# A change to a kernel

A Trainium2 kernel in raw Bass. Each change is traced through the code before it is run; then its result is given, and at the end why.

## The inputs

From the reference program:

~~~python
kernel_name = 'mk_flamingo_gated_d4_seqx_r4_73cd3e'
~~~

The reference program's inputs, by name, type and shape:

~~~text
x: float32 [16, 128, 256]
ctx_1024: float32 [16, 128, 256]
mask_BxSxS2_ik1: int32 [16, 128, 128]
g_xattn: float32 [4]
g_ffn: float32 [4]
L0_ffn_norm1_w: float32 [256]
L0_ffn_Wq: float32 [256, 256]
L0_ffn_Wk: float32 [256, 64]
L0_ffn_Wv: float32 [256, 64]
L0_ffn_Wo: float32 [256, 256]
L0_ffn_norm2_w: float32 [256]
L0_ffn_router_w: float32 [256, 8]
L0_ffn_router_b: float32 [8]
L0_ffn_W1: float32 [8, 256, 1024]
L0_ffn_b1: float32 [8, 1024]
L0_ffn_W2: float32 [8, 256, 1024]
L0_ffn_b2: float32 [8, 1024]
L0_ffn_W3: float32 [8, 1024, 256]
L0_ffn_b3: float32 [8, 256]
L1_xattn_Wq: float32 [256, 256]
L1_xattn_bq: float32 [256]
L1_xattn_Wk: float32 [256, 256]
L1_xattn_bk: float32 [256]
L1_xattn_Wv: float32 [256, 256]
L1_xattn_bv: float32 [256]
L1_xattn_Wo: float32 [256, 256]
L1_xattn_bo: float32 [256]
L1_ffn_sg_w: float32 [512, 256]
L1_ffn_su_w: float32 [512, 256]
L1_ffn_sd_w: float32 [256, 512]
L1_ffn_router_w: float32 [8, 256]
L1_ffn_routing_bias: float32 [8]
L1_ffn_wg: float32 [8, 512, 256]
L1_ffn_wu: float32 [8, 512, 256]
L1_ffn_wd: float32 [8, 256, 512]
L2_xattn_w_sim: float32 [768]
L2_xattn_b_sim: float32 [1]
L2_xattn_W_qv: float32 [1024, 256]
L2_xattn_b_qv: float32 [256]
L2_ffn_clip_x: float32 [1]
L2_ffn_clip_down: float32 [1]
L2_ffn_w_gate: float32 [704, 256]
L2_ffn_w_up: float32 [704, 256]
L2_ffn_w_down: float32 [256, 704]
L3_xattn_gamma: float32 [256]
L3_xattn_beta: float32 [256]
L3_ffn_Wg: float32 [4, 256]
L3_ffn_bg: float32 [4]
L3_ffn_Wi: float32 [1024, 256]
L3_ffn_Wo: float32 [256, 1024]
L3_ffn_A: float32 [4, 4, 256]
L3_ffn_B: float32 [4, 1024, 4]
~~~

## The kernel

This version passes the check below. Parts that the changes do not touch are left out, as marked.

~~~python
from contextlib import ExitStack
import numpy as np
import concourse.bass as bass
from concourse import mybir
ALU = mybir.AluOpType
ACT = mybir.ActivationFunctionType
AX = mybir.AxisListType.X
F32 = mybir.dt.float32
BF16 = mybir.dt.bfloat16
F32R = mybir.dt.float32r
I32 = mybir.dt.int32
U32 = mybir.dt.uint32
B, S, D = 16, 128, 256
P = 128
KD = D // P
T = B * S
NH, DH = 16, 16
NG = 4
LN_EPS = 1e-5
# ... lines 20 to 24 left out
NB = 8
# ... lines 26 to 28 left out
C_IDENT, C_DECAY, C_COS, C_SIN, C_CAUSAL, C_LESS, C_HEAD, C_IOTA, C_END = (
    0, 128, 256, 384, 512, 640, 768, 776, 792)
# ... lines 31 to 34 left out
    lag = t[None, :] - t[:, None]
# ... lines 36 to 47 left out
class Chain:
    def __init__(self, eng, sem):
        self.eng, self.sem, self.n = eng, sem, 0
    def step(self, ins):
        ins.then_inc(self.sem, 1)
        self.n += 1
    def wait(self):
        self.eng.wait_ge(self.sem, self.n)
def build(nc, I, out):
# ... lines 57 to 59 left out
    def sb_in(ctx, name, shape, dt=F32):
        return ctx.enter_context(nc.sbuf_tensor(name, shape, dt))
# ... lines 62 to 71 left out
    with top:
        X = sb_in(top, "X", [P, B, D])
        Z = sb_in(top, "Z", [P, B, D])
        CONST = sb_in(top, "CONST", [P, C_END])
        IDB = sb_in(top, "IDB", [P, P], BF16)
        GATES = sb_in(top, "GATES", [P, 8])
        STATS = sb_in(top, "STATS", [P, B, 6])
        MV = sb_in(top, "MV", [P, B, 2])
        RSTD = sb_in(top, "RSTD", [P, B])
        SMALL = sb_in(top, "SMALL", [P, 4, B])
        PS = top.enter_context(nc.psum_tensor("PS", [P, NB, BANK], F32))
        XS = nc.dram_tensor("rows_by_expert", (ROUTED * SLOTS, D), F32, kind="Internal").ap()
        YS = nc.dram_tensor("results_by_expert", (ROUTED * SLOTS, D), F32, kind="Internal").ap()
        ZT = None
# ... lines 86 to 89 left out
        IDENT = CONST[:, C_IDENT:C_IDENT + P]
# ... lines 91 to 95 left out
        CTX = sb_in(context, "CTX", [P, B, D])
        CTXT = sb_in(context, "CTXT", [P, KD, T])
        def stats(b, src):
            return nc.vector.bn_stats(STATS[:, b, :], src[:, b, :])
# ... lines 100 to 102 left out
            s_xs, s_gate, s_z0 = sem("x_stats"), sem("gates_done"), sem("zero_made")
# ... lines 104 to 119 left out
                def _(pool):
                    nc.gpsimd.memset(ZERO[:, :], 0.0).then_inc(s_z0, 1)
                @block.scalar
                def _(act):
                    act.wait_ge(s_const, 48)
                    nc.scalar.activation(GATES[:, :], GATES[:, :], ACT.Tanh).then_inc(s_gate, 1)
# ... lines 126 to 146 left out
        def layernorm(tag, rms=False, src=None, have_stats=False, turned=False, loads=()):
            src = X if src is None else src
            s_stats, s_var, s_sd, s_ok, s_zd, s_za, s_tr, s_td, s_ta, s_ld = (
                sem(f"{tag}_{n}") for n in ("stats", "var", "sd", "rstd", "z_dve", "z_act", "turned",
                                            "zt_dve", "zt_act", "loaded"))
# ... lines 152 to 155 left out
                def _(sp):
                    for dst, array in loads:
                        sp.dma_start(dst, array).then_inc(s_ld, 16)
                    if loads:
                        sp.wait_ge(s_ld, 16 * len(loads))
# ... lines 161 to 189 left out
                    def normalise(h):
                        for b in range(h * HB, (h + 1) * HB, 2):
                            nc.vector.tensor_scalar(Z[:, b, :], src[:, b, :], MV[:, b, 0:1], RSTD[:, b:b + 1],
                                                    ALU.subtract, ALU.mult).then_inc(s_zd, 1)
# ... lines 194 to 220 left out
                    def deviation(h):
                        act.wait_ge(s_var, h + 1)
                        nc.scalar.activation(SMALL[:, 1, half(h)], SMALL[:, 0, half(h)], ACT.Sqrt).then_inc(s_sd, 1)
# ... lines 224 to 246 left out
            s_tr, s_even, s_odd, s_ld = (sem(f"{tag}_{n}") for n in ("turned", "out_dve", "out_act", "loaded"))
# ... lines 248 to 251 left out
                def _(sp):
                    for tile, array in loads:
                        sp.dma_start(tile, array).then_inc(s_ld, 16)
                    if loads:
                        sp.wait_ge(s_ld, 16 * len(loads))
                @block.tensor
                def _(pe):
                    for i in range(pairs):
                        turn_pair(i, src, ident).then_inc(s_tr, 1)
                @block.vector
                def _(dve):
                    for i in range(0, pairs, 2):
                        dve.wait_ge(s_tr, i + 1)
                        nc.vector.tensor_copy(pair_target(dst, i), pair_bank(i, src.dtype)).then_inc(s_even, 1)
                @block.scalar
                def _(act):
                    for i in range(1, pairs, 2):
                        act.wait_ge(s_tr, i + 1)
                        nc.scalar.copy(pair_target(dst, i), pair_bank(i, src.dtype)).then_inc(s_odd, 1)
        def project(tag, W, sources, jobs_of, ones=None, loads=(), combine=None):
# ... lines 272 to 279 left out
                def _(sp):
                    for tile, array in loads:
                        sp.dma_start(tile, array).then_inc(s_ld, 16)
# ... lines 283 to 310 left out
                def _(act):
                    run = empties(act, "act", s_act)
                    for n in range(BLOCKS):
                        run(n)
# ... lines 315 to 331 left out
        def cols_job(src, at, dst, c, n, bias=None):
# ... lines 333 to 338 left out
        def values_job(src, at, V, heads, n, r, bias=None):
# ... lines 340 to 366 left out
                        def x_stats(j):
                            dve.wait_ge(s_x, j + 1)
                            for b in (2 * j, 2 * j + 1):
                                stats(b, X).then_inc(s_st, 1)
# ... lines 371 to 467 left out
                        def largest(h):
                            dve.wait_ge(s_s, h + 1)
                            nc.vector.tensor_reduce(NM[:, h % ER, :], both(h), AX, ALU.max, negate=True).then_inc(s_max, 1)
# ... lines 471 to 596 left out
                                def _(pe):
                                    for i in range(B // 2):
                                        pe.wait_ge(s_xr, 2 * (i // (B // 4) + 1))
                                        turn_pair(i, XR, IDENT).then_inc(s_tr, 1)
# ... lines 601 to 616 left out
        def rows_out(tag, W, srcT, empty, then, K=KD):
# ... lines 618 to 630 left out
                def _(dve):
                    for j in range(B):
                        dve.wait_ge(s_full, j + 1)
                        empty(j, PS[:, j % NB, :]).then_inc(s_empty, 1)
# ... lines 635 to 690 left out
                def _(pool):
                    pool.wait_ge(s_gb, 1)
                    for b in range(B):
                        nc.gpsimd.tensor_tensor(X[:, b, :], X[:, b, :], BIAS, ALU.add).then_inc(s_xb, 1)
                @block.vector
                def _(dve):
                    def x_stats(b):
                        dve.wait_ge(s_x, b + 1)
                        stats(b, X).then_inc(s_st, 1)
# ... lines 700 to 760 left out
                    def _(pool):
                        nc.gpsimd.iota(IOTA_T[:, :], pattern=[[1, expert_tiles]], base=0, channel_multiplier=0,
                                       allow_small_or_imprecise_dtypes=True).then_inc(s_iota, 1)
                        nc.gpsimd.memset(ONES[:, :], 1.0).then_inc(s_iota, 1)
# ... lines 765 to 895 left out
        def expert_tiles(tag, weights):
# ... lines 897 to 906 left out
            with ExitStack() as c:
                UH = sb_in(c, f"{tag}_UH", [P, RING, KD, 2, P], F32R)
                UL = sb_in(c, f"{tag}_UL", [P, RING, KD, 2, P], F32R)
                DH = sb_in(c, f"{tag}_DH", [P, RING, D], F32R)
# ... lines 911 to 1183 left out
            def x_stats(self, dve, b):
                dve.wait_ge(self.s_used, 2 * b + 2)
                stats(b, X).then_inc(self.s_st, 1)
# ... lines 1187 to 1199 left out
        def l0_moe():
# ... lines 1201 to 1203 left out
            with ExitStack() as c1:
                TE = sb_in(c1, "l0m_TE", [P, ROUTED], I32)
# ... lines 1206 to 1231 left out
                        def _(pe):
                            for i in range(B // 2):
                                pe.wait_ge(s_n, 2 * i + 2)
                                turn_pair(i, XN, IDENT).then_inc(s_tr, 1)
# ... lines 1236 to 1251 left out
                        def _(sp):
                            weights.first_tiles(sp)
                        @block.gpsimd
                        def _(pool):
                            scatter(pool, XN, SLOT, s_sc)
                        @block.vector
                        def _(dve):
                            nc.vector.scalar_tensor_tensor(out=X[:, :, :], in0=Z[:, :, :], scalar=GATES[:, 4:5],
                                                           in1=X[:, :, :], op0=ALU.mult, op1=ALU.add).then_inc(s_xh, 1)
# ... lines 1261 to 1264 left out
        def l1_moe():
            with ExitStack() as c:
                W12 = sb_in(c, "l1m_W12", [P, 2, B])
                SLOT = sb_in(c, "l1m_SLOT", [P, 2, B], U32)
                TE = sb_in(c, "l1m_TE", [P, ROUTED], I32)
# ... lines 1270 to 1289 left out
        class SharedExpert:
# ... lines 1291 to 1294 left out
            def run(self, tag, lo, hi, split=None, on_sp=None, on_pool=None, combine=None):
                UH, UL, DH, DL = self.UH, self.UL, self.DH, self.DL
# ... lines 1297 to 1316 left out
                        def _(sp):
                            if on_sp is not None:
                                on_sp(sp)
                        @block.gpsimd
                        def _(pool):
                            if on_pool is not None:
                                on_pool(pool)
# ... lines 1324 to 1440 left out
        def rows_softmax(tag, QT, extra_col, E, NMAX, mask=None, scale=1.0):
            with ExitStack() as c:
                RS = sb_in(c, f"{tag}_RS", [P, 2, B])
                LG = sb_in(c, f"{tag}_LG", [P, 4, S]) if mask else None
                s_s, s_max, s_exp, s_u, s_rec, s_e, s_m = (
                    sem(f"{tag}_{n}") for n in ("scores", "max", "exp", "extra", "recip", "softmax", "masked"))
                W = S + (1 if extra_col else 0)
                with nc.Block() as block:
                    @block.tensor
                    def _(pe):
                        for b in range(B):
                            if b >= 4:
                                pe.wait_ge(s_exp, b - 3)
                            tok = slice(b * S, (b + 1) * S)
# ... lines 1455 to 1461 left out
                            ins.then_inc(s_s, 1)
                    @block.vector
                    def _(dve):
                        for b in range(B):
                            dve.wait_ge(s_s, b + 1)
# ... lines 1467 to 1469 left out
                            if mask:
                                if b >= 4:
                                    dve.wait_ge(s_exp, b - 3)
# ... lines 1473 to 1479 left out
                            nc.vector.tensor_reduce(NMAX[:, b:b + 1], logits, AX, ALU.max,
                                                    negate=True).then_inc(s_max, 1)
                        dve.wait_ge(s_exp, B)
                        nc.vector.reciprocal(RS[:, 1, :], RS[:, 0, :]).then_inc(s_rec, 1)
                        dve.wait_ge(s_rec, 1)
# ... lines 1485 to 1489 left out
                    def _(act):
                        for b in range(B):
                            act.wait_ge(s_max, b + 1)
                            src = LG[:, b % 4, :] if mask else PS[:, b % 4, 0:S]
                            nc.scalar.activation(E[:, b, :], src, ACT.Exp, bias=NMAX[:, b:b + 1],
                                                 accum_out=RS[:, 0, b:b + 1]).then_inc(s_exp, 1)
        def turn_squares(tag, E, ET):
            s_tr, s_ev = sem(f"{tag}_turned"), sem(f"{tag}_copied")
            with nc.Block() as block:
                @block.tensor
                def _(pe):
                    for b in range(B):
                        ins = nc.tensor.transpose(PS[:, b // 4, (b % 4) * S:(b % 4 + 1) * S], E[:, b, :], IDENT)
                        if b % 4 == 3:
                            ins.then_inc(s_tr, 1)
                def copies(eng, par, copy):
                    for n in range(par, B // 4, 2):
                        eng.wait_ge(s_tr, n + 1)
                        copy(ET[:, 4 * n:4 * n + 4, :], PS[:, n, :].rearrange("p (b s) -> p b s", b=4)).then_inc(s_ev, 1)
                @block.vector
                def _(dve):
                    copies(dve, 0, nc.vector.tensor_copy)
# ... lines 1512 to 1659 stand in the diff
                def tmp(n, src):
                    return TMPQ[0:src.shape[0], n % 2, 0:src.shape[1]]
                @block.scalar
                def _(act):
                    for n, (src, ix) in enumerate(parts):
                        if n >= 2:
                            act.wait_ge(s_q, n - 1)
                        nc.scalar.activation(tmp(n, src), src, ACT.Identity, scale=inv_of(ix),
                                             bias=RND[0:src.shape[0], 0:1]).then_inc(s_r, 1)
                @block.vector
                def _(dve):
                    for n, (src, ix) in enumerate(parts):
                        dve.wait_ge(s_r, n + 1)
# ... lines 1673 to 1675 left out
                        nc.vector.tensor_scalar(dst_of(ix), tmp(n, src), -ROUND, None, ALU.add).then_inc(s_q, 1)
        def global_scale(tag, PM, OUT, clip):
            s_ar, s_st = sem(f"{tag}_largest"), sem(f"{tag}_steps")
            with nc.Block() as block:
                @block.gpsimd
                def _(pool):
                    nc.gpsimd.partition_all_reduce(OUT[:, 2:3], PM, P, bass.bass_isa.ReduceOp.max).then_inc(s_ar, 1)
# ... lines 1683 to 1690 left out
        def l2_ffn():
            FF = 704
            NC6 = -(-FF // P)
            rows_of = lambda ch: min(P, FF - ch * P)
            with ExitStack() as c:
# ... lines 1696 to 1701 left out
                FS = sb_in(c, "l2f_FS", [P, 2 * NC6])
# ... lines 1703 to 1708 left out
                with ExitStack() as c2:
# ... lines 1710 to 1718 left out
                    with nc.Block() as block:
                        @block.gpsimd
                        def _(pool):
                            nc.gpsimd.memset(ONES[:, :], 1.0).then_inc(s_one, 1)
                            nc.gpsimd.memset(RND[:, :], ROUND).then_inc(s_one, 1)
                        @block.scalar
                        def _(act):
                            nc.scalar.activation(CL[:, :], CL[:, :], ACT.Exp, scale=-1.0).then_inc(s_cl, 1)
# ... lines 1727 to 1762 left out
                    s_t, s_ev, s_dg, s_sd, s_fs = (sem(f"l2f_{n}") for n in ("w_turned", "w_copied", "diag", "sd", "fs"))
# ... lines 1764 to 1810 left out
                s_g, s_s, s_h, s_m, s_0 = (sem(f"l2f_{n}") for n in ("up", "silu", "hidden", "largest", "cleared"))
# ... lines 1812 to 1874 left out
                    def _(pool):
                        for b in range(B):
                            pool.wait_ge(s_t2, b + 1)
                            nc.gpsimd.tensor_tensor(X[:, b, :], X[:, b, :], T2(b), ALU.add).then_inc(s_x, 1)
# ... lines 1879 to 1929 left out
                    def _(act):
                        for b in range(B):
                            act.wait_ge(s_f, b + 1)
                            nc.scalar.copy(Y[:, b, :], PS[:, b % NB, 0:D]).then_inc(s_y, 1)
                    @block.vector
                    def _(dve):
                        for b in range(B):
                            dve.wait_ge(s_y, b + 1)
                            stats(b, Y).then_inc(s_ys, 1)
# ... lines 1939 to 1950 left out
                    def _(dve):
                        finish(dve, nc.vector, s_a, ON_POOL, B)
                    @block.gpsimd
                    def _(pool):
                        finish(pool, nc.gpsimd, s_b, 0, ON_POOL)
        def l3_ffn():
            FF, E4, RK = 1024, 4, 4
            NF = FF // P
            with ExitStack() as c:
# ... lines 1960 to 1966 left out
                with ExitStack() as c2:
                    WI = sb_in(c2, "l3f_WI", [P, KD, FF])
                    WO = sb_in(c2, "l3f_WO", [P, NF, D])
# ... lines 1970 to 2108 left out
                with nc.Block() as block:
                    @block.tensor
                    def _(pe):
# ... lines 2112 to 2125 left out
                        def second(u):
                            n, f = units[u]
                            pe.wait_ge(s_h1, u + 1)
                            nc.tensor.matmul(PS[:, u % 4, :], BMS[:, f * P:(f + 1) * P],
                                             LT[:, 1, n * BANK:(n + 1) * BANK], start=False, stop=True,
                                             skip_group_check=True).then_inc(s_p2, 1)
                        def down(u):
# ... lines 2133 to 2137 left out
                            for r in range(R):
                                for p, (h, w) in enumerate(((HH, WOH), (HH, WOL), (HL, WOH))):
                                    ins = nc.tensor.matmul(rows_bank(n, r), h[:, u % RING, r * P:(r + 1) * P],
                                                           w[:, f, :], start=(f == 0 and r % 2 == 0 and p == 0),
                                                           stop=(f == NF - 1 and r % 2 == 1 and p == 2),
                                                           skip_group_check=True)
# ... lines 2144 to 2216 left out
        def store():
            s_out = sem("out_stored")
            with nc.Block() as block:
                @block.sync
                def _(sp):
                    sp.dma_start(out.rearrange("b s d -> s b d"), X[:, :, :]).then_inc(s_out, 16)
                    sp.wait_ge(s_out, 16)
# ... lines 2224 to 2226 left out
        for n, steps in enumerate(layers):
# ... lines 2228 to 2234 left out
def kernel(**inputs):
# ... lines 2236 to 2242 left out
    arrays = {
# ... lines 2244 to 2259 left out
        e, _, _, ff = w.shape
        return w.reshape(e, KD, P, 2, ff).transpose(0, 2, 1, 3, 4)
    def down(w):
        e, ff, _ = w.shape
        return w.reshape(e, ff // P, P, D).transpose(0, 2, 1, 3)
    arrays["norm2_rows"] = rows(a["L0_ffn_norm2_w"])
    arrays["L0_ffn_router_w"] = a["L0_ffn_router_w"]
    arrays["l0_rb_rows"] = rows(a["L0_ffn_router_b"])
    arrays["l0_up"] = up(a["L0_ffn_W1"], a["L0_ffn_W2"])
    arrays["l0_down"] = down(a["L0_ffn_W3"])
    arrays["l0_b12"] = _np.stack([a["L0_ffn_b1"], a["L0_ffn_b2"]], 1).reshape(8, 2, 8, P).transpose(0, 3, 1, 2)
    arrays["l0_b3_rows"] = _np.broadcast_to(a["L0_ffn_b3"][:, None, :], (8, P, D))
    t = lambda w: w.transpose(0, 2, 1)
    arrays["l1_up"] = up(t(a["L1_ffn_wg"]), t(a["L1_ffn_wu"]))
    arrays["l1_down"] = down(t(a["L1_ffn_wd"]))
    arrays["l1_shared_up"] = up(a["L1_ffn_sg_w"].T[None], a["L1_ffn_su_w"].T[None])[0]
    arrays["l1_shared_down"] = down(a["L1_ffn_sd_w"].T[None])[0]
# ... lines 2277 to 2282 stand in the diff
    arrays["l2_clip_rows"] = rows(_np.concatenate([a["L2_ffn_clip_x"], a["L2_ffn_clip_down"]]))
    wrap = lambda w: _np.concatenate([w, w[:-w.shape[0] % P]], 0)
    arrays["l2_up_rows"] = _np.concatenate([wrap(a["L2_ffn_w_gate"]), wrap(a["L2_ffn_w_up"])], 0)
    arrays["L2_ffn_w_down"] = a["L2_ffn_w_down"]
    arrays["mask"] = a["mask_BxSxS2_ik1"]
    arrays["l3_gb_rows"] = _np.stack([rows(a["L3_xattn_gamma"]), rows(a["L3_xattn_beta"])], axis=1)
    arrays["l3_ga"] = _np.concatenate([a["L3_ffn_Wg"].T, a["L3_ffn_A"].reshape(16, D).T], axis=1)
    arrays["l3_bm"] = _np.pad(_np.stack([a["L3_ffn_B"].transpose(0, 2, 1).reshape(16, 1024)] * 3),
                              ((0, 0), (0, 16), (0, 0))).reshape(96, 1024)[:80]
    arrays["l3_bg_rows"] = rows(a["L3_ffn_bg"])
    arrays["l3_wi_t"] = a["L3_ffn_Wi"].T
    arrays["l3_wo_t"] = a["L3_ffn_Wo"].T
# ... lines 2295 to 2306 left out
~~~

## The check

Each version is built for the chip and then run in the instruction-level simulator with its race detector on. The run must end, and the outputs must be finite and agree with the reference within bounds. A version can fail by a data race, a semaphore race, a deadlock, NaN or inf, wrong values, a read of memory that it has not written, or a refusal by the build. The simulator fills memory that was never written with NaN and refuses most reads of bytes that still belong to an earlier tile.

## Change 1, to the kernel above

~~~diff
--- before.py
+++ after.py
@@ -1512,148 +1512,327 @@
                 @block.scalar
                 def _(act):
                     copies(act, 1, nc.scalar.copy)
+        def row_scales(c, s_var, lo, hi):
+            for b in range(lo, hi):
+                c.step(nc.vector.bn_aggr(MV[:, b, :], STATS[:, b, :]))
+            c.wait()
+            nc.vector.tensor_scalar(SMALL[:, 0, lo:hi], MV[:, lo:hi, 1], LN_EPS, None, ALU.add).then_inc(s_var, 1)
+        def row_factors(dve, c, s_sd, nth, s_ok, lo, hi):
+            dve.wait_ge(s_sd, nth)
+            c.step(nc.vector.reciprocal(RSTD[:, lo:hi], SMALL[:, 1, lo:hi]))
+            c.wait()
+            nc.vector.scalar_tensor_tensor(out=SMALL[:, 2, lo:hi], in0=MV[:, lo:hi, 0], scalar=-1.0,
+                                           in1=RSTD[:, lo:hi], op0=ALU.mult, op1=ALU.mult).then_inc(s_ok, 1)
         def l2_attention():
+            HEAD = 4
+            LAG = 10
+            GROUP = 4
             with ExitStack() as c:
                 new_zt(c)
                 WC = sb_in(c, "l2a_WC", [P, 3, KD])
+                W1 = sb_in(c, "l2a_W1", [P, KD, GROUP, GROUP])
                 BS = sb_in(c, "l2a_BS", [P, 1])
                 WQ = sb_in(c, "l2a_WQ", [P, 4 * KD, D])
                 BQ = sb_in(c, "l2a_BQ", [P, D])
                 ZW = sb_in(c, "l2a_ZW", [P, KD, T])
                 E = sb_in(c, "l2a_E", [P, B, S])
                 ET = sb_in(c, "l2a_ET", [P, B, S])
-                QH = sb_in(c, "l2a_QH", [P, KD, T])
                 CQ = sb_in(c, "l2a_CQ", [P, KD, T])
+                CW = sb_in(c, "l2a_CW", [P, B, D])
+                WB = sb_in(c, "l2a_WB", [P, 4, KD, D])
                 NM = sb_in(c, "l2a_NM", [P, B])
-                U = sb_in(c, "l2a_U", [P, B])
-                MF = sb_in(c, "l2a_MF", [P, 2, B])
-                BT = sb_in(c, "l2a_BT", [B, S])
-                BR = sb_in(c, "l2a_BR", [B, 4])
+                RS = sb_in(c, "l2a_RS", [P, 2, B])
+                MF = sb_in(c, "l2a_MF", [P, B])
+                BT = sb_in(c, "l2a_BT", [GROUP, 2, S])
+                BR = sb_in(c, "l2a_BR", [GROUP, B // GROUP, 4])
                 BA = sb_in(c, "l2a_BA", [P, B])
                 HC = sb_in(c, "l2a_HC", [P, KD, B])
-                layernorm("l2a_ln", have_stats=True, turned=True, loads=[
-                    (WC[:, :, :], I["l2_wsim_cols"]), (BS[:, :], I["l2_bsim_rows"]), (BQ[:, :], I["l2_bqv_rows"]),
-                    (WQ[:, :, :], I["L2_xattn_W_qv"].rearrange("(k p) n -> p k n", p=P))])
-                s_zw = sem("l2a_zw")
+                names_ = ("loaded", "steps", "var", "sd", "rstd", "z_dve", "z_act", "ctx_w", "ctx_w_copied", "turned",
+                          "zt", "zw", "scores", "max", "exp", "recip", "scaled", "e_turned", "et", "hq", "cq",
+                          "best", "best_turned", "best_max", "best_exp", "best_recip", "best_scaled", "batt_turned", "batt",
+                          "bar", "hc", "wb", "out", "x", "gated_bias", "xb", "stats")
+                (s_ld, s_st, s_var, s_sd, s_ok, s_zd, s_za, s_g, s_gc, s_tr, s_zt, s_zw, s_s, s_max, s_exp, s_rec,
+                 s_sc, s_etr, s_et, s_hq, s_cq, s_mf, s_mt, s_bm, s_be, s_brec, s_bs, s_bt, s_ba, s_bar, s_hc, s_wb,
+                 s_o, s_x, s_gb, s_xb, s_xst) = (sem(f"l2a_{n}") for n in names_)
+                tok = lambda b: slice(b * S, (b + 1) * S)
+                zbank = lambda b: PS[:, b % 2, 0:KD * S].rearrange("p (k s) -> p k s", k=KD)
+                sbank = PS[:, 2, 0:S]
+                small = PS[:, 3, :]
+                ebank = PS[:, 4, 0:S]
+                hbank = PS[:, 5, 0:KD * S].rearrange("p (k s) -> p k s", k=KD)
+                obank = lambda b: PS[:, 6 + b % 2, 0:D]
+                STEPS = B + LAG + 1
+                at_step = lambda t, lag: (t - lag) // GROUP if t >= lag and (t - lag) % GROUP == 0 and (t - lag) // GROUP < B // GROUP else None
+                def normalised(eng, b):
+                    eng.wait_ge(s_za if b % 2 else s_zd, b // 2 + 1)
                 with nc.Block() as block:
+                    @block.sync
+                    def _(sp):
+                        for tile, array in ((WC[:, :, :], I["l2_wsim_cols"]), (W1[:, :, :, :], I["l2_w1_columns"]),
+                                            (BS[:, :], I["l2_bsim_rows"]), (BQ[:, :], I["l2_bqv_rows"]),
+                                            (WQ[:, :, :], I["L2_xattn_W_qv"].rearrange("(k p) n -> p k n", p=P))):
+                            sp.dma_start(tile, array).then_inc(s_ld, 16)
+                    @block.tensor
+                    def _(pe):
+                        def context_product(b):
+                            if b >= 2:
+                                pe.wait_ge(s_gc, b - 1)
+                            for k in range(KD):
+                                ins = nc.tensor.matmul(obank(b), CTXT[:, k, tok(b)], WQ[:, KD + k, :],
+                                                       start=(k == 0), stop=(k == KD - 1))
+                            ins.then_inc(s_g, 1)
+                        def turn(b):
+                            normalised(pe, b)
+                            if b >= 2:
+                                pe.wait_ge(s_zt, b - 1)
+                            for k in range(KD):
+                                ins = nc.tensor.transpose(zbank(b)[:, k, :], Z[:, b, k * P:(k + 1) * P], IDENT)
+                            ins.then_inc(s_tr, 1)
+                        def scores(b):
+                            pe.wait_ge(s_zw, 2 * b + 2)
+                            if b >= 1:
+                                pe.wait_ge(s_exp, b)
+                            for k in range(KD):
+                                ins = nc.tensor.matmul(sbank, ZW[:, k, tok(b)], CTXT[:, k, tok(b)],
+                                                       start=(k == 0), stop=(k == KD - 1))
+                            ins.then_inc(s_s, 1)
+                        def turn_e(b):
+                            pe.wait_ge(s_sc, b + 1)
+                            if b >= 1:
+                                pe.wait_ge(s_et, b)
+                            nc.tensor.transpose(ebank, E[:, b, :], IDENT).then_inc(s_etr, 1)
+                        def queries(b):
+                            pe.wait_ge(s_et, b + 1)
+                            if b >= 1:
+                                pe.wait_ge(s_cq, b)
+                            for k in range(KD):
+                                ins = nc.tensor.matmul(hbank[:, k, :], CTX[:, b, k * P:(k + 1) * P], ET[:, b, :],
+                                                       start=True, stop=True, skip_group_check=True)
+                            ins.then_inc(s_hq, 1)
+                        def best_rows(g):
+                            pe.wait_ge(s_mf, g + 1)
+                            pe.wait_ge(s_zt, GROUP * (g + 1))
+                            if g >= 1:
+                                pe.wait_ge(s_hc, g)
+                            nc.tensor.matmul(small[0:GROUP, 0:S], MF[:, GROUP * g:GROUP * (g + 1)], IDENT,
+                                             start=True, stop=False)
+                            for j in range(GROUP):
+                                for k in range(KD):
+                                    ins = nc.tensor.matmul(small[0:GROUP, 0:S], W1[:, k, j, :], ZT[:, k, tok(GROUP * g + j)],
+                                                           start=False, stop=(j == GROUP - 1 and k == KD - 1))
+                            ins.then_inc(s_mt, 1)
+                        def turn_batt(g):
+                            pe.wait_ge(s_bs, g + 1)
+                            nc.tensor.transpose(small[:, 0:GROUP], BT[:, g % 2, :],
+                                                CONST[0:GROUP, C_IDENT:C_IDENT + GROUP]).then_inc(s_bt, 1)
+                        def context_mean(g):
+                            pe.wait_ge(s_ba, g + 1)
+                            for j in range(GROUP):
+                                b = GROUP * g + j
+                                for k in range(KD):
+                                    ins = nc.tensor.matmul(small[:, k * GROUP + j:k * GROUP + j + 1],
+                                                           Z[:, b, k * P:(k + 1) * P], BA[:, b:b + 1],
+                                                           start=True, stop=True, skip_group_check=True)
+                            ins.then_inc(s_bar, 1)
+                        def out_rows(b):
+                            pe.wait_ge(s_gc, B)
+                            if b >= 2:
+                                pe.wait_ge(s_x, b - 1)
+                            pe.wait_ge(s_cq, b + 1)
+                            for k in range(KD):
+                                nc.tensor.matmul(obank(b), CQ[:, k, tok(b)], WQ[:, 2 * KD + k, :],
+                                                 start=(k == 0), stop=False)
+                            nc.tensor.matmul(obank(b), ET[:, b, :], CW[:, b, :], start=False, stop=False)
+                            pe.wait_ge(s_wb, KD * (b + 1))
+                            for k in range(KD):
+                                ins = nc.tensor.matmul(obank(b), ZT[:, k, tok(b)], WB[:, b % 4, k, :],
+                                                       start=False, stop=(k == KD - 1))
+                            ins.then_inc(s_o, 1)
+                        pe.wait_ge(s_ld, 80)
+                        made = 0
+                        for n in range(2):
+                            context_product(made)
+                            made += 1
+                        for t in range(STEPS):
+                            if t < B:
+                                turn(t)
+                            for n in range(2):
+                                if made < B:
+                                    context_product(made)
+                                    made += 1
+                            if 1 <= t <= B:
+                                scores(t - 1)
+                            if at_step(t, GROUP + 1) is not None:
+                                best_rows(at_step(t, GROUP + 1))
+                            if at_step(t, GROUP + 3) is not None:
+                                turn_batt(at_step(t, GROUP + 3))
+                            if at_step(t, GROUP + 4) is not None:
+                                context_mean(at_step(t, GROUP + 4))
+                            if 3 <= t < B + 3:
+                                turn_e(t - 3)
+                            if 4 <= t < B + 4:
+                                queries(t - 4)
+                            if LAG <= t < B + LAG:
+                                out_rows(t - LAG)
+                    @block.gpsimd
+                    def _(pool):
+                        def bias(b):
+                            if b == 0:
+                                pool.wait_ge(s_gb, 1)
+                            normalised(pool, b)
+                            nc.gpsimd.tensor_tensor(X[:, b, :], X[:, b, :], BQ[:, :], ALU.add).then_inc(s_xb, 1)
+                        def weights(b):
+                            pool.wait_ge(s_hc, b // GROUP + 1)
+                            if b >= 4:
+                                pool.wait_ge(s_o, b - 3)
+                            for k in range(KD):
+                                nc.gpsimd.tensor_scalar(WB[:, b % 4, k, :], WQ[:, 3 * KD + k, :], HC[:, k, b:b + 1], None,
+                                                        ALU.mult).then_inc(s_st, 1)
+                            for k in range(KD):
+                                pool.wait_ge(s_st, KD * b + k + 1)
+                                nc.gpsimd.tensor_tensor(WB[:, b % 4, k, :], WB[:, b % 4, k, :], WQ[:, k, :],
+                                                        ALU.add).then_inc(s_wb, 1)
+                        for t in range(B + GROUP + 4):
+                            if t < B:
+                                bias(t)
+                            if t >= GROUP + 4:
+                                weights(t - GROUP - 4)
+                    @block.scalar
+                    def _(act):
+                        def deviation(n, lo, hi):
+                            act.wait_ge(s_var, n)
+                            nc.scalar.activation(SMALL[:, 1, lo:hi], SMALL[:, 0, lo:hi], ACT.Sqrt).then_inc(s_sd, 1)
+                        def normalise(b):
+                            act.wait_ge(s_ok, 1 if b < HEAD else 2)
+                            nc.scalar.activation(Z[:, b, :], X[:, b, :], ACT.Identity, bias=SMALL[:, 2, b:b + 1],
+                                                 scale=RSTD[:, b:b + 1]).then_inc(s_za, 1)
+                        def weighted(b):
+                            act.wait_ge(s_zt, b + 1)
+                            for k in range(KD):
+                                nc.scalar.activation(ZW[:, k, tok(b)], ZT[:, k, tok(b)], ACT.Identity,
+                                                     bias=WC[:, 1, k:k + 1], scale=WC[:, 2, k:k + 1]).then_inc(s_zw, 1)
+                        def exponential(b):
+                            act.wait_ge(s_max, b + 1)
+                            nc.scalar.activation(E[:, b, :], sbank, ACT.Exp, bias=NM[:, b:b + 1],
+                                                 accum_out=RS[:, 0, b:b + 1]).then_inc(s_exp, 1)
+                        def scale(b):
+                            act.wait_ge(s_rec, b + 1)
+                            nc.scalar.mul(E[:, b, :], E[:, b, :], RS[:, 1, b:b + 1]).then_inc(s_sc, 1)
+                        def copy_e(b):
+                            act.wait_ge(s_etr, b + 1)
+                            nc.scalar.copy(ET[:, b, :], ebank).then_inc(s_et, 1)
+                        def copy_context(b):
+                            act.wait_ge(s_g, b + 1)
+                            nc.scalar.copy(CW[:, b, :], obank(b)).then_inc(s_gc, 1)
+                        def batt(g):
+                            act.wait_ge(s_bm, g + 1)
+                            if g >= 2:
+                                act.wait_ge(s_bt, g - 1)
+                            nc.scalar.activation(BT[:, g % 2, :], small[0:GROUP, 0:S], ACT.Exp, bias=BR[:, g, 0:1],
+                                                 accum_out=BR[:, g, 1:2]).then_inc(s_be, 1)
+                        act.wait_ge(s_ld, 80)
+                        deviation(1, 0, HEAD)
+                        deviation(2, HEAD, B)
+                        normalise(1)
+                        copy_context(0)
+                        copy_context(1)
+                        copied = 2
+                        for t in range(STEPS):
+                            if t < B:
+                                weighted(t)
+                            if 1 <= t <= B:
+                                exponential(t - 1)
+                            if 2 <= t < B + 2:
+                                scale(t - 2)
+                            if 3 <= t < B + 3:
+                                copy_e(t - 3)
+                            if at_step(t, GROUP + 1) is not None:
+                                batt(at_step(t, GROUP + 1))
+                            if t % 2 and t + 2 < B:
+                                normalise(t + 2)
+                            for n in range(2):
+                                if copied < B:
+                                    copy_context(copied)
+                                    copied += 1
                     @block.vector
                     def _(dve):
-                        nc.vector.tensor_scalar(ZW[:, 0, :], ZT[:, 0, :], WC[:, 2, 0:1], WC[:, 1, 0:1],
-                                                ALU.mult, ALU.add).then_inc(s_zw, 1)
-                    @block.scalar
-                    def _(act):
-                        nc.scalar.activation(ZW[:, 1, :], ZT[:, 1, :], ACT.Identity, bias=WC[:, 1, 1:2],
-                                             scale=WC[:, 2, 1:2]).then_inc(s_zw, 1)
-                rows_softmax("l2a_s", ZW, (WC[:, 0, :].rearrange("p (k o) -> p k o", o=1), U), E, NM)
-                turn_squares("l2a_e", E, ET)
-                s_q, s_a, s_d = sem("l2a_q"), sem("l2a_q_act"), sem("l2a_q_dve")
-                s_st, s_pe, s_ex, s_zc = sem("l2a_steps"), sem("l2a_pe"), sem("l2a_batt_exp"), sem("l2a_zc_dve")
-                QB = 4
-                with nc.Block() as block:
-                    def bank(b):
-                        return PS[:, b % QB, 0:KD * S].rearrange("p (k s) -> p k s", k=KD)
-                    @block.tensor
-                    def _(pe):
-                        def q(lo, hi):
-                            for b in range(lo, hi):
-                                if b >= QB:
-                                    pe.wait_ge(s_a, b - QB + 1)
-                                for k in range(KD):
-                                    ins = nc.tensor.matmul(bank(b)[:, k, :], CTX[:, b, k * P:(k + 1) * P], ET[:, b, :],
-                                                           start=True, stop=True, skip_group_check=True)
-                                ins.then_inc(s_q, 1)
-                        pe.wait_ge(s_st, 2)
-                        nc.tensor.transpose(PS[0:B, 4, 0:S], MF[:, 1, :], IDENT).then_inc(s_pe, 1)
-                        q(0, 4)
-                        pe.wait_ge(s_st, 5)
-                        nc.tensor.transpose(PS[:, 5, 0:B], BT[:, :], CONST[0:B, C_IDENT:C_IDENT + B]).then_inc(s_pe, 1)
-                        q(4, 6)
-                        pe.wait_ge(s_st, 6)
-                        for k in range(KD):
-                            for b in range(B):
-                                ins = nc.tensor.matmul(PS[:, 6, k * B + b:k * B + b + 1], Z[:, b, k * P:(k + 1) * P],
-                                                       BA[:, b:b + 1], start=True, stop=True, skip_group_check=True)
-                        ins.then_inc(s_pe, 1)
-                        q(6, B)
-                    @block.scalar
-                    def _(act):
-                        def q(lo, hi):
-                            for b in range(lo, hi):
-                                act.wait_ge(s_q, b + 1)
-                                nc.scalar.copy(QH[:, :, b * S:(b + 1) * S], bank(b)).then_inc(s_a, 1)
-                        act.wait_ge(s_st, 3)
-                        nc.scalar.activation(BT[:, :], PS[0:B, 4, 0:S], ACT.Exp, bias=BR[:, 0:1],
-                                             accum_out=BR[:, 1:2]).then_inc(s_ex, 1)
-                        q(0, 8)
-                        act.wait_ge(s_st, 7)
-                        for b in range(B):
-                            nc.scalar.mul(ZW[:, 1, b * S:(b + 1) * S], ZT[:, 1, b * S:(b + 1) * S],
-                                          HC[:, 1, b:b + 1]).then_inc(s_ex, 1)
-                            if b % 2 == 0:
-                                q(8 + b // 2, 9 + b // 2)
-                    @block.vector
-                    def _(dve):
-                        def cq(lo, hi):
-                            for b in range(lo, hi):
-                                dve.wait_ge(s_a, b + 1)
-                                nc.vector.tensor_tensor(CQ[:, :, b * S:(b + 1) * S], QH[:, :, b * S:(b + 1) * S],
-                                                        ZT[:, :, b * S:(b + 1) * S], ALU.mult).then_inc(s_d, 1)
-                        ch = Chain(dve, s_st)
-                        ch.step(nc.vector.tensor_tensor(MF[:, 0, :], U[:, :], NM[:, :], ALU.subtract))
-                        ch.wait()
-                        ch.step(nc.vector.tensor_scalar(MF[:, 1, :], MF[:, 0, :], BS[:, 0:1], None, ALU.add))
-                        dve.wait_ge(s_pe, 1)
-                        ch.step(nc.vector.tensor_reduce(BR[:, 0:1], PS[0:B, 4, 0:S], AX, ALU.max, negate=True))
-                        dve.wait_ge(s_ex, 1)
-                        ch.step(nc.vector.reciprocal(BR[:, 2:3], BR[:, 1:2]))
-                        ch.wait()
-                        ch.step(nc.vector.tensor_scalar(BT[:, :], BT[:, :], BR[:, 2:3], None, ALU.mult))
-                        cq(0, 2)
-                        dve.wait_ge(s_pe, 2)
-                        ch.step(nc.vector.tensor_copy(BA[:, :], PS[:, 5, 0:B]))
-                        cq(2, 4)
-                        dve.wait_ge(s_pe, 3)
-                        ch.step(nc.vector.tensor_copy(HC[:, :, :], PS[:, 6, 0:KD * B].rearrange("p (k b) -> p k b", k=KD)))
-                        ch.wait()
-                        for b in range(B):
-                            nc.vector.tensor_scalar(ZW[:, 0, b * S:(b + 1) * S], ZT[:, 0, b * S:(b + 1) * S],
-                                                    HC[:, 0, b:b + 1], None, ALU.mult).then_inc(s_zc, 1)
-                        cq(4, B)
-                out_product("l2a_o", (ZT, QH, CQ, ZW), WQ, BQ[:, :], 2)
-        def out_product(tag, feats, W, BIAS, gate):
-            NT = len(feats)
-            s_full, s_x, s_gb, s_xb, s_st = (
-                sem(f"{tag}_{n}") for n in ("out", "out_added", "gated_bias", "bias_added", "stats"))
-            with nc.Block() as block:
-                @block.tensor
-                def _(pe):
-                    for b in range(B):
-                        if b >= NB:
-                            pe.wait_ge(s_x, b - NB + 1)
-                        for n in range(NT):
-                            for k in range(KD):
-                                ins = nc.tensor.matmul(PS[:, b % NB, 0:D], feats[n][:, k, b * S:(b + 1) * S],
-                                                       W[:, n * KD + k, :], start=(n == 0 and k == 0),
-                                                       stop=(n == NT - 1 and k == KD - 1))
-                        ins.then_inc(s_full, 1)
-                @block.gpsimd
-                def _(pool):
-                    pool.wait_ge(s_gb, 1)
-                    for b in range(B):
-                        nc.gpsimd.tensor_tensor(X[:, b, :], X[:, b, :], BIAS, ALU.add).then_inc(s_xb, 1)
-                @block.vector
-                def _(dve):
-                    nc.vector.tensor_scalar(BIAS, BIAS, GATES[:, gate:gate + 1], None, ALU.mult).then_inc(s_gb, 1)
-                    for b in range(B + 1):
-                        if b < B:
+                        ch = Chain(dve, sem("l2a_dve_steps"))
+                        def normalise(b):
+                            nc.vector.tensor_scalar(Z[:, b, :], X[:, b, :], MV[:, b, 0:1], RSTD[:, b:b + 1],
+                                                    ALU.subtract, ALU.mult).then_inc(s_zd, 1)
+                        def columns(b):
+                            dve.wait_ge(s_tr, b + 1)
+                            nc.vector.tensor_copy(ZT[:, :, tok(b)], zbank(b)).then_inc(s_zt, 1)
+                        def largest(b):
+                            dve.wait_ge(s_s, b + 1)
+                            nc.vector.tensor_reduce(NM[:, b:b + 1], sbank, AX, ALU.max, negate=True).then_inc(s_max, 1)
+                        def recip(b):
+                            dve.wait_ge(s_exp, b + 1)
+                            nc.vector.reciprocal(RS[:, 1, b:b + 1], RS[:, 0, b:b + 1]).then_inc(s_rec, 1)
+                        def products(b):
+                            dve.wait_ge(s_hq, b + 1)
+                            nc.vector.tensor_tensor(CQ[:, :, tok(b)], hbank, ZT[:, :, tok(b)], ALU.mult).then_inc(s_cq, 1)
+                        def best(g):
+                            dve.wait_ge(s_max, GROUP * (g + 1))
+                            nc.vector.tensor_scalar(MF[:, GROUP * g:GROUP * (g + 1)], NM[:, GROUP * g:GROUP * (g + 1)],
+                                                    -1.0, BS[:, 0:1], ALU.mult, ALU.add).then_inc(s_mf, 1)
+                        def batt_max(g):
+                            dve.wait_ge(s_mt, g + 1)
+                            nc.vector.tensor_reduce(BR[:, g, 0:1], small[0:GROUP, 0:S], AX, ALU.max,
+                                                    negate=True).then_inc(s_bm, 1)
+                        def batt_scale(g):
+                            dve.wait_ge(s_be, g + 1)
+                            nc.vector.reciprocal(BR[:, g, 2:3], BR[:, g, 1:2]).then_inc(s_brec, 1)
+                            dve.wait_ge(s_brec, g + 1)
+                            nc.vector.tensor_scalar(BT[:, g % 2, :], BT[:, g % 2, :], BR[:, g, 2:3], None,
+                                                    ALU.mult).then_inc(s_bs, 1)
+                        def batt_copy(g):
+                            dve.wait_ge(s_bt, g + 1)
+                            nc.vector.tensor_copy(BA[:, GROUP * g:GROUP * (g + 1)], small[:, 0:GROUP]).then_inc(s_ba, 1)
+                        def mean_copy(g):
+                            dve.wait_ge(s_bar, g + 1)
+                            nc.vector.tensor_copy(HC[:, :, GROUP * g:GROUP * (g + 1)],
+                                                  small[:, 0:KD * GROUP].rearrange("p (k j) -> p k j", k=KD)).then_inc(s_hc, 1)
+                        def add(b):
                             dve.wait_ge(s_xb, b + 1)
-                            dve.wait_ge(s_full, b + 1)
-                            nc.vector.scalar_tensor_tensor(out=X[:, b, :], in0=PS[:, b % NB, 0:D],
-                                                           scalar=GATES[:, gate:gate + 1], in1=X[:, b, :],
-                                                           op0=ALU.mult, op1=ALU.add).then_inc(s_x, 1)
-                        if b >= 1:
-                            dve.wait_ge(s_x, b)
-                            stats(b - 1, X).then_inc(s_st, 1)
+                            dve.wait_ge(s_o, b + 1)
+                            nc.vector.scalar_tensor_tensor(out=X[:, b, :], in0=obank(b), scalar=GATES[:, 2:3],
+                                                           in1=X[:, b, :], op0=ALU.mult, op1=ALU.add).then_inc(s_x, 1)
+                        def x_stats(b):
+                            dve.wait_ge(s_x, b + 1)
+                            stats(b, X).then_inc(s_xst, 1)
+                        row_scales(ch, s_var, 0, HEAD)
+                        row_scales(ch, s_var, HEAD, B)
+                        row_factors(dve, ch, s_sd, 1, s_ok, 0, HEAD)
+                        normalise(0)
+                        row_factors(dve, ch, s_sd, 2, s_ok, HEAD, B)
+                        dve.wait_ge(s_ld, 80)
+                        nc.vector.tensor_scalar(BQ[:, :], BQ[:, :], GATES[:, 2:3], None, ALU.mult).then_inc(s_gb, 1)
+                        for t in range(STEPS):
+                            if t % 2 == 0 and t + 2 < B:
+                                normalise(t + 2)
+                            if t < B:
+                                columns(t)
+                            if 1 <= t <= B:
+                                largest(t - 1)
+                            if at_step(t, GROUP) is not None:
+                                best(at_step(t, GROUP))
+                            if at_step(t, GROUP + 1) is not None:
+                                batt_max(at_step(t, GROUP + 1))
+                            if at_step(t, GROUP + 2) is not None:
+                                batt_scale(at_step(t, GROUP + 2))
+                            if at_step(t, GROUP + 3) is not None:
+                                batt_copy(at_step(t, GROUP + 3))
+                            if at_step(t, GROUP + 4) is not None:
+                                mean_copy(at_step(t, GROUP + 4))
+                            if 2 <= t < B + 2:
+                                recip(t - 2)
+                            if 4 <= t < B + 4:
+                                products(t - 4)
+                            if LAG <= t < B + LAG:
+                                add(t - LAG)
+                            if LAG + 1 <= t < B + LAG + 1:
+                                x_stats(t - LAG - 1)
         def quantise(tag, parts, inv_of, dst_of, TMPQ):
             s_r, s_c, s_q = sem(f"{tag}_rounded"), sem(f"{tag}_clipped"), sem(f"{tag}_whole")
             with nc.Block() as block:
@@ -2277,6 +2456,8 @@
     arrays["l1_rw_t"] = a["L1_ffn_router_w"].T
     arrays["l1_rb_rows"] = rows(a["L1_ffn_routing_bias"])
     arrays["l2_wsim_cols"] = a["L2_xattn_w_sim"].reshape(3, KD, P).transpose(2, 0, 1)
+    w1 = a["L2_xattn_w_sim"][:D].reshape(KD, P).T
+    arrays["l2_w1_columns"] = _np.stack([_np.pad(w1[:, :, None], ((0, 0), (0, 0), (j, 3 - j))) for j in range(4)], axis=2)
     arrays["l2_bsim_rows"] = rows(a["L2_xattn_b_sim"])
     arrays["l2_bqv_rows"] = rows(a["L2_xattn_b_qv"])
     arrays["L2_xattn_W_qv"] = a["L2_xattn_W_qv"]
~~~

### Trace

1. The diff in order, no judgement.
 - `row_scales`, `row_factors`: new DVE helpers over MV, STATS, SMALL, RSTD, with s_var, s_sd, s_ok.
 - `l2_attention` allocations: W1, CW, WB, RS added; QH and U gone; MF, BT, BR reshaped; 37 named semaphores plus a DVE chain.
 - One block replaces layernorm, ZW, softmax, turning, query and output blocks. PSUM: banks 0/1 `zbank`, 2 `sbank`, 3 `small`, 4 `ebank`, 5 `hbank`, 6/7 `obank`.
 - SP: five loads on s_ld. PE, Pool, ACT, DVE: staged loops, STEPS = 27.
 - `out_product` deleted.
 - Host: `l2_w1_columns` added.

2. Names and counts. `names_` has 37 entries ("loaded" to "stats") and the target tuple has 37 (s_ld to s_xst), in matching order. "out" maps to s_o, "best_recip" to s_brec. The five loads give 5*16 = 80, the full total that PE, ACT and DVE wait for, so no partial count is used.

3. Space, per partition. X, Z, CTX, CTXT are 16 KiB each: 64. ZT, ZW, CQ, CW add 64, E and ET 16, WQ 8, WB 8, BQ 1: 161 KiB. CONST is 3168 bytes and the rest is small, about 166 KiB in all against roughly 208. This fits with room.

4. Statistics. `row_scales(ch, s_var, 0, HEAD)` issues four bn_aggr steps, `c.wait()`, then SMALL row 0. ACT waits s_var 1 and 2 for the two square roots. `row_factors` waits s_sd, writes RSTD, waits its chain, then increments s_ok. DVE `normalise(0)` reads RSTD behind that `c.wait()`. ACT waits s_ok 1 for b below 4, otherwise 2. The same-engine read after write is therefore fenced. Later `x_stats` rewrites STATS, long after bn_aggr finished.

5. Who normalises which batch? DVE: 0, then t+2 for even t: 2 to 14. ACT: 1, then t+2 for odd t: 3 to 15. `normalised` waits s_za or s_zd for b//2+1: b = 15 needs s_za 8, and ACT makes eight. Pool overwrites X[b] only after that wait, so the normalising read of X is over.

6. Banks 6/7. Can a context product overwrite an uncopied one? Product 2 waits s_gc 1, product 15 waits s_gc 14. ACT copies 0 and 1 first, then two per step, reaching 15 at t=6. `out_rows` waits `s_gc, B`, then from b=2 `s_x, b - 1`. Bank 6 at b=2 waits for add(0). Neither ACT nor DVE can still be reading it.

7. Banks 0/1, 2, 4, 5. turn(b) waits s_zt b-1, which is columns(b-2). scores(b) waits s_exp b, and exponential waits s_max, so both readers of bank 2 finish and never overlap. turn_e waits s_et b; queries waits s_cq b. Each bank has one user at a time, as the Trainium skill's PSUM page demands by bank and quadrant.

8. Bank 3 carries three products per group. best_rows -> s_mt -> batt_max -> s_bm -> ACT exp -> s_be -> batt_scale -> s_bs -> turn_batt -> s_bt -> batt_copy -> s_ba -> context_mean -> s_bar -> mean_copy -> s_hc -> next best_rows, which waits `s_hc, g`. The ring is closed. In best_rows one start=True is followed by eight accumulating matmuls with nothing else in bank 3 between them. BT slot g%2 is rewritten only after s_bt g-1.

9. Does the staging deadlock? PE t=1: context_product(4) needs s_gc 3, from ACT t=0 after weighted(0), which needs only columns(0). Then scores(0) -> largest(0) -> exponential(0). At t=5: PE best_rows(0) needs s_mf 1 (DVE t=4, where best follows largest(3)). DVE batt_max(0) precedes recip(3), and needs only best_rows, which precedes turn_e(2). ACT scale(3) needs that recip, copy_e(2) needs turn_e(2), whose scale(2) ran at ACT t=4; then batt(0). DVE batt_scale(0) at t=6, PE turn_batt(0) at 7, context_mean(0) at 8, mean_copy(0) at 8. No cycle.

10. Middle and last trips. PE t=10 out_rows(0) needs s_wb 2, from Pool t=8 after s_hc 1. weights(4) needs s_hc 2 (DVE t=12) and s_o 1 (PE t=10). out_rows(4) at t=14 follows. Last: best(3) at t=16 waits s_max 16, with largest(15) just before it; mean_copy(3) at t=20; weights(12) needs s_o 9 (PE t=18); out_rows(12) at t=22. add(15) is t=25, x_stats(15) t=26, the last step.

11. Pool `weights`: two tensor_scalars increment s_st to 2b+1 and 2b+2, and each tensor_tensor waits 2b+k+1. Only Pool increments it, in order. The Trainium skill's GPSIMD page warns about cross-core reads; here each core reads its own partitions, with a wait anyway. Operands are all SBUF. WB slot b%4 waits s_o b-3, the end of out_rows(b-4). WQ was loaded as seen through s_gb, since DVE waited s_ld first.

12. Does `products` read ZT without waiting s_zt? It waits s_hq, reached through queries, s_et and ACT, which had waited s_zt for this b. E in place in `scale` waits s_rec, which follows s_exp. products takes one PSUM input and one SBUF input, legal for DVE.

13. Values. Old features were ZT, QH, CQ, ZT*HC against W blocks 0 to 3. Now ET.T @ (ctx @ W1block) equals QH.T @ block 1; CQ uses `2 * KD + k`; WB = block 3 scaled per input row by HC, plus block 0. The sum matches. The old MF was U - NM + BS; the new one is -NM + BS transposed, plus w1.z from W1, whose column j alone is nonzero, so row j receives batch 4g+j. `np.stack(axis=2)` gives [P, KD, 4, 4], the tile's shape. HC columns k*4+j match "p (k j)".

14. Unseen matters: whether a left-out line calls `out_product`, and the semaphore supply (a handful more here). Printed lines decide none of them against the change.

15. Weighing: no fault was found. The riskiest access is the triple reuse of bank 3 across PE, DVE and ACT, closed by `pe.wait_ge(s_hc, g)`; next is the WB ring, closed by `pool.wait_ge(s_o, b - 3)`. The forecast is that the version passes, with some doubt left to unprinted lines.

Verdict before the run: it passes the check (chance of passing: 80 in 100).

### Result

The version passed the check. It also gave the right result on a Trainium2 chip.

## Why change 1 passed

A near version deadlocked:

~~~text
DeadlockException: Deadlock detected!
simulate(): machine quiescent with 76 timeline(s) still parked — deadlock:
  core 0 I-11552: parked on SemWait { wait: SyncWait { sync_type: semaphore, id: 111, ant_name: Some("l2a_ctx_w_copied"), wait_mode: sem_ge_imm, wait_value: Some(1), wait_reg: None }, receive_overhead_ns: 29 }
  core 0 I-12071: parked on SemWait { wait: SyncWait { sync_type: semaphore, id: 109, ant_name: Some("l2a_z_act"), wait_mode: sem_ge_imm, wait_value: Some(2), wait_reg: None }, receive_overhead_ns: 35 }
[cut]
~~~

From that version to this one:

~~~diff
--- before.py
+++ after.py
@@ -1651,5 +1651,5 @@
                         pe.wait_ge(s_ld, 80)
                         made = 0
-                        for n in range(3):
+                        for n in range(2):
                             context_product(made)
                             made += 1
@@ -1735,5 +1735,7 @@
                         deviation(2, HEAD, B)
                         normalise(1)
-                        copied = 0
+                        copy_context(0)
+                        copy_context(1)
+                        copied = 2
                         for t in range(STEPS):
                             if t < B:
@@ -1749,5 +1751,5 @@
                             if t % 2 and t + 2 < B:
                                 normalise(t + 2)
-                            for n in range(2 + (t == 0)):
+                            for n in range(2):
                                 if copied < B:
                                     copy_context(copied)
~~~

The fragile place is the start of the PE queue. `context_product(b)` waits `pe.wait_ge(s_gc, b - 1)` once b is 2, and `turn(0)` stands behind whatever the prologue issues. Here `for n in range(2):` issues only products 0 and 1, which wait for no copy, so `turn(0)` is always reached. ACT also runs `copy_context(0)` and `copy_context(1)` before its loop, ahead of `weighted(0)`.

The near version issued three products first. Product 2 waited for s_gc 1, but ACT started at `copied = 0` and reached its first copy only after `weighted(0)`. That waits s_zt 1, from `columns(0)`, which waits s_tr 1, from `turn(0)`, queued behind product 2. The cycle is PE, ACT, DVE, PE.

The message shows a wait on `l2a_ctx_w_copied` for 1, which only product 2 asks for. The wait on `l2a_z_act` for 2 is likely Pool's `normalised(pool, 3)`, a consequence: ACT makes that increment at t=1, beyond its block.

By the code, either edit alone opens this cycle only at product 2 (not run); at t=1 `scores(0)` would still stand behind a product that waits for a copy which ACT makes only after `exponential(0)`. In the loop, products 2t+2 and 2t+3 need s_gc up to 2t+2, exactly what ACT has copied by the end of step t-1. The rule comes from the code: each queue issues in order and stops at an unmet wait.

The trace in hindsight. The forecast was right. Step 6 comes nearest to deciding it: "product 2 waits s_gc 1" and "ACT copies 0 and 1 first" are both true, but they serve an overwrite question. Step 9 starts its deadlock walk at t=1 and says "No cycle" without showing that PE's two opening products wait for no copy, so the start-up risk is only partly closed. The recounts agree: 37 names, 80, 161 KiB, copies ending at t=6, s_o 9, last step 26.

Step 13's match of the new w1 term with the old U rests on left-out lines of `rows_softmax`. The result settles step 14's doubts: callers of `out_product` and semaphore supply.

To carry over. When separate blocks are merged into one software-pipelined block, trace each engine's prologue before its first loop step: check that no ring-slot wait there needs a release which the other engine issues only after work that depends on an instruction queued behind that wait.
